# Earlier start of the adjacency prologue: reordered constant set-up on GpSimd, later waits for x and the gate biases, and renamed or pruned semaphores

A Trainium2 kernel in raw Bass, reviewed for correctness before it was run.

## The reference

~~~python
import numpy as np
import jax
import jax.numpy as jnp
def _softmax(x, axis=-1):
    return jax.nn.softmax(x, axis=axis)
def _gelu(x):
    return jax.nn.gelu(x, approximate=True)
def _silu(x):
    return jax.nn.silu(x)
def _sigmoid(x):
    return jax.nn.sigmoid(x)
def _layernorm(x, axis=-1, eps=1e-05):
    m = jnp.mean(x, axis=axis, keepdims=True)
    v = jnp.var(x, axis=axis, keepdims=True)
    return (x - m) / jnp.sqrt(v + eps)
def _scatter_add(tgt, idx, src, axis=0):
    return tgt.at[idx].add(src)
def _segment_sum(src, seg, n):
    return jax.ops.segment_sum(src, seg, n)
kernel_name = 'mk_adj_preln_d2_adj_r2_e2e5a5'
def setup_inputs(seed: int=0):
    np.random.seed(seed)
    _w = jnp.asarray
    def _rec_inputs():
        import jax
        import jax.numpy as jnp
        _gk = jax.random.key(seed)
        x = -0.0003929 + 0.9999 * jax.random.normal(jax.random.fold_in(_gk, 1), (32, 256, 128), jnp.float32)
        _a = jax.random.bernoulli(jax.random.fold_in(_gk, 2), 0.015625, (256, 256))
        _a = jnp.logical_or(_a, jnp.swapaxes(_a, -1, -2))
        _a = jnp.logical_or(_a, jnp.eye(256, dtype=bool))
        _af = _a.astype(jnp.float32)
        _d = jnp.maximum(_af.sum(-1), 1.0) ** (-0.5)
        _af = _af * _d[..., :, None] * _d[..., None, :]
        adj = _af
        return (x, adj)
    x, adj = _rec_inputs()
    def _L0_gnn_setup():
        import jax, jax.numpy as jnp
        import numpy as np
        B, N, D_IN, HID, D_OUT = (64, 512, 128, 128, 128)
        key = jax.random.key(seed)
        kf, ka, kw1, kw2 = jax.random.split(key, 4)
        features = jax.random.normal(kf, (B, N, D_IN), dtype=jnp.float32)
        A = jax.random.uniform(ka, (N, N), dtype=jnp.float32)
        A = 0.5 * (A + A.T)
        lim1 = float(np.sqrt(6.0 / (D_IN + HID)))
        lim2 = float(np.sqrt(6.0 / (HID + D_OUT)))
        W1 = jax.random.uniform(kw1, (D_IN, HID), minval=-lim1, maxval=lim1, dtype=jnp.float32)
        b1 = jnp.zeros((HID,), jnp.float32)
        W2 = jax.random.uniform(kw2, (HID, D_OUT), minval=-lim2, maxval=lim2, dtype=jnp.float32)
        b2 = jnp.zeros((D_OUT,), jnp.float32)
        return {'features': features, 'A': A, 'W1': W1, 'b1': b1, 'W2': W2, 'b2': b2}
    _L0_gnn_all = _L0_gnn_setup()
    _L0_gnn_in = {k: v for k, v in _L0_gnn_all.items() if k in ('W1', 'b1', 'W2', 'b2')}
    del _L0_gnn_all
    def _L1_gnn_setup():
        import jax, jax.numpy as jnp
        import numpy as np
        B, T, D, H = (64, 1024, 128, 128)
        MAX_SKIP = 4
        def _lstm_last(Wih, Whh, bih, bhh, xs):
            N, _, Hd = xs.shape
            bias = bih + bhh
            def step(carry, x_t):
                h, c = carry
                g = x_t @ Wih.T + h @ Whh.T + bias
                i, f, gg, o = jnp.split(g, 4, axis=-1)
                c = jax.nn.sigmoid(f) * c + jax.nn.sigmoid(i) * jnp.tanh(gg)
                h = jax.nn.sigmoid(o) * jnp.tanh(c)
                return ((h, c), None)
            init = (jnp.zeros((N, Hd), xs.dtype), jnp.zeros((N, Hd), xs.dtype))
            (h_last, _), _ = jax.lax.scan(step, init, jnp.swapaxes(xs, 0, 1))
            return h_last
        key = jax.random.key(seed)
        ks = jax.random.split(key, 8)
        s = 0.05
        x = jax.random.normal(ks[0], (B, T, D), jnp.float32)
        adj = jax.random.uniform(ks[1], (T, T), jnp.float32) / T
        Wg0 = jax.random.normal(ks[2], (D, H), jnp.float32) * s
        bg0 = jnp.zeros((H,), jnp.float32)
        Wg1 = jax.random.normal(ks[3], (H, H), jnp.float32) * s
        bg1 = jnp.zeros((H,), jnp.float32)
        Wih = jax.random.normal(ks[4], (MAX_SKIP, 4 * H, H), jnp.float32) * s
        Whh = jax.random.normal(ks[5], (MAX_SKIP, 4 * H, H), jnp.float32) * s
        bih = jax.random.normal(ks[6], (MAX_SKIP, 4 * H), jnp.float32) * s
        bhh = jax.random.normal(ks[7], (MAX_SKIP, 4 * H), jnp.float32) * s
        return dict(x=x, adj=adj, Wg0=Wg0, bg0=bg0, Wg1=Wg1, bg1=bg1, Wih=Wih, Whh=Whh, bih=bih, bhh=bhh)
    _L1_gnn_all = _L1_gnn_setup()
    _L1_gnn_in = {k: v for k, v in _L1_gnn_all.items() if k in ('Wg0', 'bg0', 'Wg1', 'bg1', 'Wih', 'Whh', 'bih', 'bhh')}
    del _L1_gnn_all
    return {'x': x, 'adj': adj, 'L0_gnn_W1': _L0_gnn_in['W1'], 'L0_gnn_b1': _L0_gnn_in['b1'], 'L0_gnn_W2': _L0_gnn_in['W2'], 'L0_gnn_b2': _L0_gnn_in['b2'], 'L1_gnn_Wg0': _L1_gnn_in['Wg0'], 'L1_gnn_bg0': _L1_gnn_in['bg0'], 'L1_gnn_Wg1': _L1_gnn_in['Wg1'], 'L1_gnn_bg1': _L1_gnn_in['bg1'], 'L1_gnn_Wih': _L1_gnn_in['Wih'], 'L1_gnn_Whh': _L1_gnn_in['Whh'], 'L1_gnn_bih': _L1_gnn_in['bih'], 'L1_gnn_bhh': _L1_gnn_in['bhh']}
def reference(x, adj, L0_gnn_W1, L0_gnn_b1, L0_gnn_W2, L0_gnn_b2, L1_gnn_Wg0, L1_gnn_bg0, L1_gnn_Wg1, L1_gnn_bg1, L1_gnn_Wih, L1_gnn_Whh, L1_gnn_bih, L1_gnn_bhh):
    import jax
    import jax.numpy as jnp
    def _L0_gnn_ref(features, A, W1, b1, W2, b2):
        import jax, jax.numpy as jnp
        import numpy as np
        B, N, D_IN, HID, D_OUT = (64, 512, 128, 128, 128)
        deg = jnp.sum(A, axis=0) + jnp.sum(A, axis=1) - jnp.diagonal(A)
        d_inv_sqrt = jnp.where(deg > 0, jax.lax.rsqrt(deg), 0.0)
        L = jnp.diag(deg) - A
        L_norm = d_inv_sqrt[:, None] * L * d_inv_sqrt[None, :]
        _, U = jnp.linalg.eigh(L_norm)
        agg = jnp.einsum('mn,bnd->bmd', U.T, features)
        h = jax.nn.relu(agg @ W1 + b1)
        out = h @ W2 + b2
        return jnp.einsum('nm,bmd->bnd', U, out)
    def _L1_gnn_ref(x, adj, Wg0, bg0, Wg1, bg1, Wih, Whh, bih, bhh):
        import jax, jax.numpy as jnp
        import numpy as np
        B, T, D, H = (64, 1024, 128, 128)
        MAX_SKIP = 4
        def _lstm_last(Wih, Whh, bih, bhh, xs):
            N, _, Hd = xs.shape
            bias = bih + bhh
            def step(carry, x_t):
                h, c = carry
                g = x_t @ Wih.T + h @ Whh.T + bias
                i, f, gg, o = jnp.split(g, 4, axis=-1)
                c = jax.nn.sigmoid(f) * c + jax.nn.sigmoid(i) * jnp.tanh(gg)
                h = jax.nn.sigmoid(o) * jnp.tanh(c)
                return ((h, c), None)
            init = (jnp.zeros((N, Hd), xs.dtype), jnp.zeros((N, Hd), xs.dtype))
            (h_last, _), _ = jax.lax.scan(step, init, jnp.swapaxes(xs, 0, 1))
            return h_last
        h = jax.nn.relu(jnp.einsum('ts,bsh->bth', adj, x @ Wg0 + bg0))
        h = jax.nn.relu(jnp.einsum('ts,bsh->bth', adj, h @ Wg1 + bg1))
        Bv, Tv, Hd = h.shape
        for p in range(1, MAX_SKIP + 1):
            nw = Tv // p
            wins = h[:, :nw * p, :].reshape(Bv * nw, p, Hd)
            last = _lstm_last(Wih[p - 1], Whh[p - 1], bih[p - 1], bhh[p - 1], wins)
            idx = jnp.arange(nw) * p + (p - 1)
            h = h.at[:, idx, :].set(last.reshape(Bv, nw, Hd))
        return h
    h = jnp.maximum(_layernorm(x, axis=-1), 0.0)
    x = x + _L0_gnn_ref(h, adj, L0_gnn_W1, L0_gnn_b1, L0_gnn_W2, L0_gnn_b2)
    h = jnp.maximum(_layernorm(x, axis=-1), 0.0)
    x = x + _L1_gnn_ref(h, adj, L1_gnn_Wg0, L1_gnn_bg0, L1_gnn_Wg1, L1_gnn_bg1, L1_gnn_Wih, L1_gnn_Whh, L1_gnn_bih, L1_gnn_bhh)
    return x
_drawn_inputs = setup_inputs
def setup_inputs(seed=0):
    import zlib
    import numpy as np
    out = dict(_drawn_inputs(seed))
    spreads = {'L0_gnn_b1': (0.0, 0.1),
     'L0_gnn_b2': (0.0, 0.1),
     'L1_gnn_bg0': (0.0, 0.8),
     'L1_gnn_bg1': (0.0, 0.8)}
    factors = {'L1_gnn_Wg0': 8.0,
     'L1_gnn_Wg1': 8.0,
     'L1_gnn_Wih': 7.944,
     'L1_gnn_Whh': 8.0,
     'L1_gnn_bih': 3.172,
     'L1_gnn_bhh': 3.219}
    for name, (base, spread) in spreads.items():
        noise = np.random.default_rng([zlib.crc32(name.encode()), seed]).standard_normal(out[name].shape)
        drawn = base * np.exp(spread * noise) if base else spread * noise
        out[name] = jnp.asarray(drawn.astype(out[name].dtype))
    for name, factor in factors.items():
        out[name] = (out[name] * factor).astype(out[name].dtype)
    return out
~~~

## The kernel before

This version passed the check below.

Parts that the change does not touch are left out, as marked.

~~~python
from contextlib import ExitStack
import concourse.bass as bass
from concourse import mybir
F32 = mybir.dt.float32
BF16 = mybir.dt.bfloat16
ALU = mybir.AluOpType
ACT = mybir.ActivationFunctionType
AX = mybir.AxisListType
P = 128
TINY = 1e-30
E2_MIN = 1e-20
BIG = 1e15
MINOR_MIN = 1e-25
EPS = 1e-5
N_SKIP = 4
GATE = {"i": 0, "f": 1, "g": 2, "o": 3}
def gnn_kernel(nc, x, adj, W1, b1, W2, b2, Wg0, bg0, Wg1, bg1, Wih, Whh, bih, bhh, out):
    BATCH, N, D = x.shape
    NB = N // P
    K = N - 1
    WIDE_STEPS = P - 1
    CH = 16
    STEPS = N // 2
    ROWS = P // 2
    LANES = N // ROWS
    NCH = STEPS // CH
    WIDTH = (64, 128, 64)
    PTS = max(WIDTH)
    FINE = PTS // LANES
    SPAN = 4.0
    SWEEPS = len(WIDTH)
    CUTS = N // 16 - 1
    PAIRS = BATCH // 2
    GROUPS = BATCH // 4
    SLOTS = 4
    UNITS = [(1, 0, 0), (1, 0, 1)] + [(p, t, None) for p in range(2, N_SKIP + 1) for t in range(p)]
    assert D == P and NB == 2
    with ExitStack() as ctx:
        def sb(name, shape, dt=F32):
            return ctx.enter_context(nc.sbuf_tensor(name, shape, dt))
        def sem(name):
            return ctx.enter_context(nc.semaphore(name))
        bank = [ctx.enter_context(nc.psum_tensor(f"bank{i}", [P, 512], F32)) for i in range(8)]
# ... lines 44 to 49 left out
        X = sb("X", [P, NB, BATCH, D])
        H = sb("H", [P, NB, BATCH, D])
        O = sb("O", [P, NB, BATCH, D])
# ... lines 53 to 62 left out
        A = sb("A", [P, NB, N]); V = sb("V", [P, NB, N]); tmp = sb("tmp", [P, NB, N])
# ... lines 64 to 74 left out
        RT = sb("RT", [P, NB, N]); MT = sb("MT", [P, NB, N]); Rm = sb("Rm", [P, NB, N])
        o_rows = O[:].rearrange("p b a d -> p (b a d)").rearrange("p (r n) -> p r n", n=N)
        RVT, QT, Yn, IP = (o_rows[:, i:i + 2] for i in (24, 26, 28, 30))
        dbc = sb("dbc", [P, N]); ne2 = sb("ne2", [P, N + 1])
        gl = sb("gl", [P, N]); gh = sb("gh", [P, N]); off = sb("off", [P, N]); bnd = sb("bnd", [P, 8])
        lam = sb("lam", [P, PTS]); pa = sb("pa", [P, PTS]); pm = sb("pm", [P, PTS]); pr = sb("pr", [P, PTS])
        sgn = sb("sgn", [P, CH + 1, PTS], BF16); chg = sb("chg", [P, CH, PTS], BF16)
        S65 = sb("S65", [P, PTS + 1])
        poly = o_rows[:, 0:9].rearrange("p r (i w) -> p (r i) w", w=PTS)
        ind0, ind1 = (o_rows[:, i:i + 2].rearrange("p r n -> p (r n)") for i in (10, 12))
        down = o_rows[:, 14:15].rearrange("p r (i w) -> p (r i) w", w=PTS)
        mid = o_rows[:, 15:18].rearrange("p r (i w) -> p (r i) w", w=PTS)
        cnt = sb("cnt", [P, LANES]); lo = sb("lo", [P, LANES]); junk3 = sb("junk3", [P, LANES, 64]); lamj = sb("lamj", [P, 2])
        dl4, q4, r4, gam, delta, aa, bb, zl, zr = (o_rows[:, i:j] for i, j in (
# ... lines 89 to 103 left out
        HT = O[:].rearrange("p b a d -> p (b a d)").rearrange("p (a n) -> p a n", n=N)
        h_rows = H[:].rearrange("p b a d -> p (b a d)").rearrange("p (r n) -> p r n", n=N)
        gates = h_rows[:, 0:4 * SLOTS].rearrange("p (q g) n -> p q g n", g=4)
        cell, hst, ig, tc = (h_rows[:, (4 + i) * SLOTS:(5 + i) * SLOTS] for i in range(4))
        S = {n: sem(n) for n in """x_in adj_in w_in b_in lw_in consts dve_link colsum deg_rdy root0 diag_rdy drow_rdy lap_rdy
            lt_rdy adjT_rdy adjT_cp wlt_ps wlt_cp biases
            x_ready xrow_act xrow_dve sigma_ready root_ready vrow_ready half_ready beta_ready g1_ready g2_ready c_ready y_ready
            p_ready vel_ready cols_ready half_upd t1_ready t0_ready low_upd y01_ready y0_ready sigt_ready pool_link ncv_ready pm_ready pvc_ready ncp_ready prow_ready dot_ready u_ready upd
            ln_stats ln_root ln_rstd ln_norm ln_relu
            wy_act wy_pool wy_pe d_rows d_rdy poly_half sgn_ready chg_ready sweep_ps sweep_used ends_in ends_ps down_cp loc_in loc_ps sgn_carry
            z_norm z_root z_signed zt_ps zt_cp u_ps u_cp
            hT_ps hT_cp hw_ps hw_cp l0_agg l0_hid l0_hids l0_o l0_os l0_y l0_x ln2_stats ln2_root ln2_norm ln2_relu
            l1_agg l1_aggs l1_y l1_ys l1_agg2 l1_agg2s l1_z l1_zs bgm_ps
            gate_ps gate_act cell_rdy tanh_rdy h_rdy ig_rdy fc_rdy tr_ps out_add out_dma""".split()}
        block = ctx.enter_context(nc.Block())
        def halves(t):
            return t.rearrange("p (b n) -> p b n", b=NB)
        def unit(u):
            gr, r = divmod(u, len(UNITS) * SLOTS)
            i, q = divmod(r, SLOTS)
# ... lines 124 to 130 left out
        def _(sp):
            sp.dma_start(adj_sb[:], adj.rearrange("(b p) n -> p b n", p=P)).then_inc(S["adj_in"], 16)
            xv = x.rearrange("a (b p) d -> p b a d", p=P)
            for b in range(NB):
                sp.dma_start(X[:, b], xv[:, b]).then_inc(S["x_in"], 16)
            for t, w in ((W1s, W1), (W2s, W2), (Wg0s, Wg0), (Wg1s, Wg1)):
                sp.dma_start(t[:], w).then_inc(S["w_in"], 16)
            for i, w in enumerate((Wih, Whh)):
                sp.dma_start(Wl[:, i], w.rearrange("k (g p) d -> p k g d", p=P)).then_inc(S["lw_in"], 16)
            with nc.allow_non_contiguous_dma(reason="bias columns"):
                for i, w in enumerate((b1, bg1)):
                    sp.dma_start(bias_col[:, i:i + 1], w.rearrange("(p o) -> p o", o=1)).then_inc(S["b_in"], 16)
                for i, w in enumerate((b2, bg0)):
                    sp.dma_start(bias_row[:, i, :], w.rearrange("(o d) -> o d", o=1)).then_inc(S["b_in"], 16)
                sp.dma_start(bg1row[:], bg1.rearrange("(o d) -> o d", o=1)).then_inc(S["b_in"], 16)
                for i, w in enumerate((bih, bhh)):
                    sp.dma_start(gate_in[:, i], w.rearrange("k (g p) -> p k g", p=P)).then_inc(S["b_in"], 16)
            ov = out.rearrange("a (b p) d -> p b a d", p=P)
            for c in range(PAIRS):
                sp.wait_ge(S["out_add"], c + 1)
                for b in range(NB):
                    sp.dma_start(ov[:, b, 2 * c:2 * c + 2], X[:, b, 2 * c:2 * c + 2]).then_inc(S["out_dma"], 16)
            sp.wait_ge(S["out_dma"], 16 * NB * PAIRS)
        @block.gpsimd
        def _(pool):
            g = nc.gpsimd
            for t, val in ((ident, 0.0), (below, 1.0), (ones, 1.0), (V, 0.0), (negbeta, 0.0), (cc, 1.0), (sgn, 1.0)):
                g.memset(t[:], val).then_inc(S["consts"], 1)
            g.iota(fine[:], pattern=[[1, FINE]], base=0, channel_multiplier=0, allow_small_or_imprecise_dtypes=True).then_inc(S["consts"], 1)
            g.iota(tau_row[:], pattern=[[2 * ROWS, LANES], [0, 2], [2, ROWS]], base=1 - N, channel_multiplier=0, allow_small_or_imprecise_dtypes=True).then_inc(S["consts"], 1)
            for i, o in enumerate((0, ROWS)):
                pool.wait_ge(S["consts"], 9 + 2 * i)
                g.iota(grid[o:o + ROWS], pattern=[[1, WIDTH[0]]], base=0, channel_multiplier=WIDTH[0], allow_small_or_imprecise_dtypes=True).then_inc(S["consts"], 1)
                pool.wait_ge(S["consts"], 10 + 2 * i)
                g.iota(tau_col[o:o + ROWS], pattern=[[2 * ROWS, LANES]], base=1 - N, channel_multiplier=2, allow_small_or_imprecise_dtypes=True).then_inc(S["consts"], 1)
            pool.wait_ge(S["consts"], 13)
            g.affine_select(out=ident[:], in_=ident[:], compare_op=ALU.not_equal, fill=1.0, base=0,
                            pattern=[[P, NB], [-1, N]], channel_multiplier=1).then_inc(S["consts"], 1)
            g.affine_select(out=below[:], in_=below[:], compare_op=ALU.is_gt, fill=0.0, base=0,
                            pattern=[[P, NB], [-1, N]], channel_multiplier=1).then_inc(S["consts"], 1)
            pool.wait_ge(S["consts"], 15)
            for o in range(2):
                for i in range(2):
                    g.tensor_copy(sel[:, o, i], ident[:, 0, o * ROWS:(o + 1) * ROWS]).then_inc(S["consts"], 1)
            pool.wait_ge(S["consts"], 19)
            g.tensor_tensor(fold[:], sel[:, 0], sel[:, 1], ALU.add).then_inc(S["consts"], 1)
            pool.wait_ge(S["b_in"], 16 * 7)
            g.tensor_tensor(gate_b[:], gate_in[:, 0], gate_in[:, 1], ALU.add).then_inc(S["biases"], 1)
            for k in range(K):
                c0 = k + 1
                b0 = 0 if k < P - 1 else 1
                nb, c, vrow = negbeta[:, k:k + 1], cc[:, k:k + 1], vrow2[:, k % 2]
                if k:
                    pool.wait_ge(S["upd"], k)
                else:
                    pool.wait_ge(S["half_upd"], 1)
                if k + 1 < K:
                    g.tensor_tensor(t0[:, b0:2], A[:, b0:2, c0:c0 + 1], below[:, b0:2, c0:c0 + 1], ALU.mult).then_inc(S["t0_ready"], 1)
                pool.wait_ge(S["sigma_ready"], k + 1)
                g.tensor_scalar(sigt[:], sigma[:], TINY, None, ALU.max).then_inc(S["sigt_ready"], 1)
                pool.wait_ge(S["beta_ready"], k + 1)
                g.tensor_scalar(vt[:, b0:2], ident[:, b0:2, c0:c0 + 1], nb, None, ALU.mult).then_inc(S["pool_link"], 1)
                pool.wait_ge(S["pool_link"], 2 * k + 1)
                g.tensor_tensor(V[:, b0:2, k:k + 1], vt[:, b0:2], xcol[:, b0:2], ALU.add).then_inc(S["pool_link"], 1)
                pool.wait_ge(S["p_ready"], k + 1)
                g.tensor_tensor(pm1[:, b0:2], pcol[:, b0:2, 0], below[:, b0:2, c0], ALU.mult).then_inc(S["pm_ready"], 1)
                pool.wait_ge(S["pm_ready"], k + 1)
                pool.wait_ge(S["vel_ready"], k + 1)
                pool.wait_ge(S["c_ready"], k + 1)
                g.tensor_scalar(pvc[:, b0:2], pm1[:, b0:2], vrow[:, c0:c0 + 1], c, ALU.mult, ALU.mult).then_inc(S["pvc_ready"], 1)
                pool.wait_ge(S["pvc_ready"], k + 1)
                g.tensor_tensor(t1[:, b0:2, 0], t0[:, b0:2, 0], pvc[:, b0:2], ALU.subtract).then_inc(S["t1_ready"], 1)
            def wy(i):
                act, me = S["wy_act"], S["wy_pool"]
# ... lines 205 to 209 left out
                elif i == 1:
                    pool.wait_ge(act, 2)
                    g.affine_select(out=Pm[:], in_=Gs[:], compare_op=ALU.is_gt, fill=0.0, base=0,
                                    pattern=[[-P, NB], [1, N]], channel_multiplier=-1).then_inc(me, 1)
                elif i == 2:
                    pool.wait_ge(act, 4)
                    g.tensor_tensor(RT[:], ident[:], PmT[:], ALU.subtract).then_inc(me, 1)
                    g.tensor_tensor(MT[:], ident[:], PmT[:], ALU.add).then_inc(me, 1)
                elif i < 17 and i % 2 == 1:
                    r = (i - 3) // 2
                    pool.wait_ge(act, 5 + 3 * r)
                    g.tensor_tensor(IP[:], ident[:], Pm[:], ALU.add).then_inc(me, 1)
                elif i == 18:
                    pool.wait_ge(act, 27)
                    g.tensor_tensor(Yn[:], Yn[:], ident[:], ALU.add).then_inc(me, 1)
                    pool.wait_ge(me, 12)
                    g.tensor_tensor(Yn[:], Yn[:], ident[:], ALU.add).then_inc(me, 1)
                elif i == 21:
                    pool.wait_ge(act, 30)
                    g.tensor_tensor(QT[:], QT[:], ident[:], ALU.add).then_inc(me, 1)
            wy(0)
            for b in range(NB):
                pool.wait_ge(S["ln_norm"], BATCH * (b + 1))
                g.tensor_scalar(H[:, b], H[:, b], 0.0, None, ALU.max).then_inc(S["ln_relu"], 1)
            for s in range(SWEEPS):
                w = WIDTH[s]
                for c in range(NCH):
                    u = s * NCH + c
                    for h in range(2):
# ... lines 239 to 241 left out
                        o = 8 * h
                        g.tensor_tensor(chg[:, o:o + 8, 0:w], sgn[:, o + 1:o + 9, 0:w], sgn[:, o:o + 8, 0:w], ALU.mult).then_inc(S["chg_ready"], 1)
                    pool.wait_ge(S["chg_ready"], 2 * u + 2)
                    if c + 1 < NCH:
                        g.tensor_copy(sgn[:, 0], sgn[:, CH]).then_inc(S["sgn_carry"], 1)
                    else:
                        g.memset(sgn[:, 0], 1.0).then_inc(S["sgn_carry"], 1)
                    if u + 1 <= 21:
                        wy(u + 1)
        @block.scalar
        def _(act):
# ... lines 253 to 257 left out
            for k in range(K):
                c0 = k + 1
                vrow = vrow2[:, k % 2]
                act.wait_ge(S["xrow_act"], k + 1)
                a(junk[:, c0:N], bank[3][:, c0:N], ACT.Square, accum_out=sigma[:]).then_inc(S["sigma_ready"], 1)
                act.wait_ge(S["sigma_ready"], k + 1)
                a(root[:], sigma[:], ACT.Sqrt).then_inc(S["root_ready"], 1)
                a(vrow[:, c0:N], bank[3][:, c0:N], ACT.Copy).then_inc(S["vrow_ready"], 1)
# ... lines 266 to 359 left out
            for u in range(total + 1):
                if u < total:
                    gr, (p, t, part), q = unit(u)
                    n = 256 if p == 1 else 2 * (N // p)
                    act.wait_ge(S["gate_ps"], u + 1)
                    if u >= SLOTS:
                        act.wait_ge(S["h_rdy"], u + 1 - SLOTS)
                    for gt, fn in (("f", ACT.Sigmoid), ("i", ACT.Sigmoid), ("g", ACT.Tanh), ("o", ACT.Sigmoid)):
                        if gt == "f" and t == 0:
                            continue
                        i = GATE[gt]
                        ins = a(gates[:, q, i, 0:n], bank[2 * q + i // 2][:, 256 * (i % 2):256 * (i % 2) + n], fn,
                                bias=gate_b[:, p - 1, i:i + 1])
                    ins.then_inc(S["gate_act"], 1)
                if u:
                    gr, (p, t, part), q = unit(u - 1)
                    n = 256 if p == 1 else 2 * (N // p)
                    act.wait_ge(S["cell_rdy"], u)
                    a(tc[:, q, 0:n], cell[:, q, 0:n], ACT.Tanh).then_inc(S["tanh_rdy"], 1)
        @block.tensor
        def _(pe):
# ... lines 381 to 387 left out
            def tr256(dst, src):
                for b in range(NB):
                    for j in range(NB):
                        last = nc.tensor.transpose(bank[dst][:, j * N + b * P:j * N + (b + 1) * P], src[:, b, j * P:(j + 1) * P], idf)
                return last
            pe.wait_ge(S["adj_in"], 16)
            pe.wait_ge(S["consts"], 20)
            tr256(6, adj_sb).then_inc(S["adjT_rdy"], 1)
            for j in range(NB):
                for b in range(NB):
                    last = mm(bank[0][:, j:j + 1], adj_sb[:, b, j * P:(j + 1) * P], ones[:, 0:1], start=(b == 0), stop=(b == 1))
            last.then_inc(S["colsum"], 1)
            pe.wait_ge(S["diag_rdy"], 1)
# ... lines 401 to 405 left out
            for k in range(K):
                bl = (0, 1) if k < P - 1 else (1,)
                pe.wait_ge(S["x_ready"], k + 1)
                to = ((3, "xrow_act"), (4, "xrow_dve"))
                for dst, s_ in (to[::-1] if k < WIDE_STEPS else to):
# ... lines 411 to 413 left out
                if k < P - 1:
                    if k:
                        pe.wait_ge(S["low_upd"], k)
                    mm(bank[6][:, 0:1], A[:, 1, 0:P], xcol[:, 1, :], start=True, stop=True).then_inc(S["y01_ready"], 1)
                pe.wait_ge(S["p_ready"], k + 1)
                for b in bl:
                    last = nc.tensor.transpose(bank[5][:, b * P:(b + 1) * P], pcol[:, b, :].to_broadcast([P, P]), idf)
                last.then_inc(S["prow_ready"], 1)
            pe.wait_ge(S["d_rows"], 1)
            for b in range(NB):
                last = mm(bank[5][:, 0:N], ones[:], tmp[:, b, :], start=(b == 0), stop=(b == 1))
            last.then_inc(S["d_rdy"], 1)
            def wy(i):
                act, pool, me = S["wy_act"], S["wy_pool"], S["wy_pe"]
                if i == 1:
# ... lines 429 to 460 left out
            for s in range(SWEEPS):
                w = WIDTH[s]
                for c in range(NCH):
# ... lines 464 to 476 left out
                    if c == 0 and s:
                        pe.wait_ge(S["sweep_used"], s)
                    for h in range(2):
                        pe.wait_ge(S["chg_ready"], 2 * u + h + 1)
# ... lines 481 to 485 left out
                for o in range(2):
                    last = mm(bank[6 + o][:, 0:2 * w], sel[:, o].rearrange("p a r -> p (a r)"), poly[:, 0:2, 0:w], start=True, stop=True)
                last.then_inc(S["ends_ps"], 1)
                if s == 0:
                    pe.wait_ge(S["loc_in"], 1)
                    for j in range(LANES):
                        mm(bank[7][:, j * P:j * P + w + 1], ind0[0:ROWS, j * P:(j + 1) * P], S65[0:ROWS, 0:w + 1], start=True, stop=True)
                        last = mm(bank[7][:, j * P + w + 1:j * P + w + 2], ind1[0:ROWS, j * P:(j + 1) * P], ones[0:ROWS, 0:1], start=True, stop=True)
                    last.then_inc(S["loc_ps"], 1)
            pe.wait_ge(S["ln_relu"], 2)
            pe.wait_ge(S["wy_act"], 30)
            pe.wait_ge(S["wlt_cp"], 8)
            pe.wait_ge(S["w_in"], 64)
            for c in range(PAIRS + 1):
                if c < PAIRS:
                    if c >= 2:
                        pe.wait_ge(S["hT_cp"], c - 1)
                    for j in range(4):
                        last = nc.tensor.transpose(bank[2 + c % 2][:, j * P:(j + 1) * P], H[:, j % 2, 2 * c + j // 2, :], idf)
                    last.then_inc(S["hT_ps"], 1)
                if c >= 1:
                    e = c - 1
                    pe.wait_ge(S["hT_cp"], e + 1)
                    if e >= 2:
                        pe.wait_ge(S["hw_cp"], e - 1)
                    for j in range(4):
                        last = mm(bank[4 + e % 2][:, j * P:(j + 1) * P], aggs[:, e % 2, j * P:(j + 1) * P], W1s[:], start=True, stop=True)
                    last.then_inc(S["hw_ps"], 1)
            pe.wait_ge(S["hw_cp"], PAIRS)
            pe.wait_ge(S["w_in"], 64)
            pe.wait_ge(S["b_in"], 16 * 7)
            pe.wait_ge(S["down_cp"], SWEEPS)
            mm(bank[6][:, 0:D], ones[0:1, :], bias_row[:, 0, :], start=True, stop=True)
            for b in range(NB):
                last = mm(bank[6][0:1, N:2 * N], ones[:, 0:1], adjT[:, b, :], start=(b == 0), stop=(b == 1))
            last.then_inc(S["bgm_ps"], 1)
            pe.wait_ge(S["biases"], 2)
            for b in range(NB):
                mm(bank[5][:, b * P:(b + 1) * P], rowsum_T[:, b * P:(b + 1) * P], bias_row[:, 1, :], start=True, stop=True)
# ... lines 525 to 541 left out
            for c in range(PAIRS + 2):
# ... lines 543 to 546 left out
                if 1 <= c <= PAIRS:
                    e = c - 1
                    pe.wait_ge(S["l0_hids"], e + 1)
                    if e >= 2:
                        pe.wait_ge(S["l0_os"], e - 1)
                    for j in range(4):
                        last = mm(bank[4 + e % 2][:, j * P:(j + 1) * P], hid[:, e % 2, j * P:(j + 1) * P], W2s[:], start=True, stop=True)
                    last.then_inc(S["l0_o"], 1)
                if c >= 3 and c % 2:
                    gr = (c - 3) // 2
                    pe.wait_ge(S["u_cp"], 2)
                    pe.wait_ge(S["l0_os"], 2 * gr + 2)
                    for b in range(NB):
                        i = NB * gr + b
                        if i >= 2:
                            pe.wait_ge(S["l0_y"], i - 1)
                        for m in range(NB):
                            last = mm(bank[6 + i % 2][:], UT[:, m, b * P:(b + 1) * P], O[:, m, 4 * gr:4 * gr + 4, :], start=(m == 0), stop=(m == 1))
                        last.then_inc(S["l0_x"], 1)
            for c in range(PAIRS + 1):
                if c < PAIRS:
                    pe.wait_ge(S["ln2_relu"], c + 1)
                    if c >= 2:
                        pe.wait_ge(S["l1_aggs"], c - 1)
                    aggregate(c % 2, c, adjT).then_inc(S["l1_agg"], 1)
                if c >= 1:
                    e = c - 1
                    pe.wait_ge(S["l1_aggs"], e + 1)
                    if e >= 2:
                        pe.wait_ge(S["l1_ys"], e - 1)
                    for j in range(4):
                        last = mm(bank[2 + e % 2][:, j * P:(j + 1) * P], aggs[:, e % 2, j * P:(j + 1) * P], Wg0s[:], start=True, stop=True)
                    last.then_inc(S["l0_agg"], 1)
            for c in range(PAIRS + 1):
                if c < PAIRS:
                    pe.wait_ge(S["l1_y"], c + 1)
                    if c >= 2:
                        pe.wait_ge(S["l1_agg2s"], c - 1)
                    aggregate(4 + c % 2, c, adjT).then_inc(S["l1_agg2"], 1)
                if c >= 1:
                    e = c - 1
                    pe.wait_ge(S["l1_agg2s"], e + 1)
                    if e >= 2:
                        pe.wait_ge(S["l1_zs"], e - 1)
                    mm(bank[6 + e % 2][:], Wg1s[:], aggs[:, e % 2], start=True, stop=True).then_inc(S["l0_hid"], 1)
            pe.wait_ge(S["wlt_cp"], 8)
            u = 0
            for gr in range(PAIRS // SLOTS):
                for (p, t, part) in UNITS:
                    for q in range(SLOTS):
                        c = SLOTS * gr + q
# ... lines 598 to 600 left out
                        else:
                            pe.wait_ge(S["gate_act"], u + 1 - SLOTS)
                            if not (p == 1 and part == 0):
                                pe.wait_ge(S["h_rdy"], u + 1 - SLOTS)
                        for gt in ("f", "i", "g", "o"):
                            if gt == "f" and t == 0:
# ... lines 607 to 610 left out
                            if t:
                                last = mm(dst, WlT[:, 1, p - 1, i, :], hst[:, q, 0:n], start=False, stop=True)
                        last.then_inc(S["gate_ps"], 1)
                        u += 1
            for c in range(PAIRS):
                pe.wait_ge(S["h_rdy"], len(UNITS) * PAIRS)
                if c >= 2:
                    pe.wait_ge(S["out_add"], c - 1)
                for a_ in range(2):
                    for b in range(NB):
                        last = nc.tensor.transpose(bank[c % 2][:, (b * 2 + a_) * P:(b * 2 + a_ + 1) * P], HT[:, 2 * c + a_, b * P:(b + 1) * P], idf)
                last.then_inc(S["tr_ps"], 1)
        @block.vector
        def _(dve):
# ... lines 625 to 629 left out
                dve.wait_ge(S["dve_link"], n_link[0])
            def mark(ins):
                n_link[0] += 1
                return ins.then_inc(S["dve_link"], 1)
            tt, ts, stt = v.tensor_tensor, v.tensor_scalar, v.scalar_tensor_tensor
            dve.wait_ge(S["adj_in"], 16)
            dve.wait_ge(S["consts"], 20)
            link(v.tensor_reduce(rs[:], adj_sb[:], AX.X, ALU.add))
            link(tt(tmp[:], adj_sb[:], ident[:], ALU.mult))
            link(v.tensor_reduce(dg[:], tmp[:], AX.X, ALU.add))
            link(tt(rs[:], rs[:], dg[:], ALU.subtract))
            dve.wait_ge(S["colsum"], 1)
            link(tt(deg[:], rs[:], bank[0][:, 0:2], ALU.add))
# ... lines 643 to 655 left out
                ins = stt(out=A[:, b], in0=A[:, b], scalar=dinv[:, b:b + 1], in1=drow[:], op0=ALU.mult, op1=ALU.mult)
            ins.then_inc(S["lap_rdy"], 1)
            dve.wait_ge(S["lt_rdy"], 1)
            link(tt(A[:], A[:], halves(bank[2][:]), ALU.add))
            ts(A[:], A[:], 0.5, None, ALU.mult).then_inc(S["half_upd"], 1)
            dve.wait_ge(S["half_upd"], 1)
            dve.wait_ge(S["x_in"], 32)
            NORM_AT = P
            def norm1(k, h):
                n = 2 * (k - NORM_AT) + h
                b, i = divmod(n % (NB * BATCH), BATCH)
                if n < 0:
                    return
                if n < 64:
                    v.bn_stats(stats[:, b, i, :], X[:, b, i, :])
                elif n < 128:
                    ins = v.bn_aggr(mv[:, b, i, :], stats[:, b, i, :])
                    if n == 127:
                        link(ins)
                        ts(mv[:, :, :, 1], mv[:, :, :, 1], EPS, None, ALU.add).then_inc(S["ln_stats"], 1)
# ... lines 676 to 678 left out
                elif 140 <= n < 204:
# ... lines 680 to 682 left out
                    ts(H[:, b, i], X[:, b, i], mv[:, b, i, 0:1], stats[:, b, i, 0:1], ALU.subtract, ALU.mult).then_inc(S["ln_norm"], 1)
            tt(xcol[:], A[:, :, 0:1], below[:, :, 0:1], ALU.mult).then_inc(S["x_ready"], 1)
            for k in range(K):
                c0 = k + 1
# ... lines 687 to 690 left out
                norm1(k, 0)
                dve.wait_ge(S["xrow_dve"], k + 1)
                ts(half[:], xr[:, c0:c0 + 1], 0.0, 0.5, ALU.is_ge, ALU.subtract).then_inc(S["half_ready"], 1)
                if k:
                    dve.wait_ge(S["upd"], k)
                for b in bl:
                    e = P if b == 0 else N
                    ins = v.tensor_tensor_reduce(out=junk2[:, b, c0:e], in0=A[:, b, c0:e], in1=xr[:, c0:e], scale=1.0, scalar=0.0,
                                                 op0=ALU.mult, op1=ALU.add, accum_out=y[:, b:b + 1])
                    ins.then_inc(S["y_ready"], 1)
                    if b == (1 if k < WIDE_STEPS else b0):
                        dve.wait_ge(S["root_ready"], k + 1)
# ... lines 703 to 787 left out
            for s in range(SWEEPS):
# ... lines 789 to 833 left out
                link(stt(out=m4, in0=m0, scalar=e2mid[:], in1=m1, op0=ALU.mult, op1=ALU.add))
                link(tt(m0, m4, m2, ALU.mult))
                link(ts(m1, m0, 0.0, 2.0, ALU.is_gt, ALU.mult))
                link(ts(m2, m3, 0.0, 2.0, ALU.is_gt, ALU.mult))
                link(tt(m3, m1, m2, ALU.subtract))
                dve.wait_ge(S["sweep_ps"], 2 * (s + 1) * NCH)
                v.tensor_reduce(S65[:, 0:w], bank[0][:].rearrange("p (g i) -> p i g", i=w), AX.X, ALU.add).then_inc(S["sweep_used"], 1)
                dve.wait_ge(S["sweep_used"], s + 1)
                link(tt(S65[:, 0:w], S65[:, 0:w], m3, ALU.add))
                if s == 0:
                    link(v.memset(S65[:, w:w + 1], 1.0))
                    tau = tau_row[:].rearrange("p q a r -> p (q a r)")
                    link(ts(ind1, tau, S65[:, w - 1:w], None, ALU.is_gt))
                    link(ts(ind0, tau, S65[:, 0:1], None, ALU.is_gt))
                    tt(ind0, ind0, ind1, ALU.subtract).then_inc(S["loc_in"], 1)
                    dve.wait_ge(S["loc_ps"], 1)
                    for j in range(LANES):
                        link(ts(junk3[:, j], bank[7][:, j * P:j * P + w], tau_col[:, j:j + 1], None, ALU.is_lt, ALU.add, accum_out=cnt[:, j:j + 1]))
                        link(tt(cnt[:, j:j + 1], cnt[:, j:j + 1], bank[7][:, j * P + w:j * P + w + 1], ALU.mult))
                        link(stt(out=cnt[:, j:j + 1], in0=bank[7][:, j * P + w + 1:j * P + w + 2], scalar=float(w), in1=cnt[:, j:j + 1], op0=ALU.mult, op1=ALU.add))
                else:
                    for j in range(LANES):
                        link(ts(junk3[:, j, 0:f], S65[:, j * f:(j + 1) * f], tau_col[:, j:j + 1], None, ALU.is_lt, ALU.add, accum_out=cnt[:, j:j + 1]))
                link(ts(cnt[:], cnt[:], -1.0, 0.0, ALU.add, ALU.max))
                base = bnd[:, 3:4].to_broadcast([P, LANES]) if s == 0 else lo[:]
                link(stt(out=lo[:], in0=cnt[:], scalar=step, in1=base, op0=ALU.mult, op1=ALU.add))
            half_step = bnd[:, 6:7]
            link(ts(half_step, step, 0.5, None, ALU.mult))
            for o in range(2):
# ... lines 863 to 976 left out
            def norm2(gr):
                dve.wait_ge(S["ln2_root"], gr + 1)
                link(v.reciprocal(stats2[:, :, 4 * gr:4 * gr + 4, 0], rstd2[:, :, 4 * gr:4 * gr + 4]))
                for i in range(4 * gr, 4 * gr + 4):
                    for b in range(NB):
                        ins = ts(H[:, b, i], X[:, b, i], mv2[:, b, i, 0:1], stats2[:, b, i, 0:1], ALU.subtract, ALU.mult)
                    if i % 2:
                        ins.then_inc(S["ln2_norm"], 1)
            for c in range(1, PAIRS + 2):
                if c <= PAIRS:
                    e = c - 1
                    dve.wait_ge(S["l0_o"], e + 1)
                    tt(O[:, :, 2 * e:2 * e + 2, :], bank[4 + e % 2][:].rearrange("p (a b d) -> p b a d", a=2, b=NB),
                       b2bc[:].unsqueeze(1).unsqueeze(1).to_broadcast([P, NB, 2, D]), ALU.add).then_inc(S["l0_os"], 1)
                if c >= 3 and c % 2:
                    gr = (c - 3) // 2
                    for b in range(NB):
                        i = NB * gr + b
                        dve.wait_ge(S["l0_x"], i + 1)
                        xs = X[:, b, 4 * gr:4 * gr + 4, :]
                        tt(xs, xs, bank[6 + i % 2][:].rearrange("p (a d) -> p a d", a=4), ALU.add).then_inc(S["l0_y"], 1)
                    if gr:
                        norm2(gr - 1)
                    dve.wait_ge(S["l0_y"], NB * (gr + 1))
                    mine = [(b, i) for b in range(NB) for i in range(4 * gr, 4 * gr + 4)]
                    for b, i in mine:
                        ins = v.bn_stats(stats2[:, b, i, :], X[:, b, i, :])
                    link(ins)
                    for b, i in mine:
                        ins = v.bn_aggr(mv2[:, b, i, :], stats2[:, b, i, :])
                    link(ins)
                    ts(mv2[:, :, 4 * gr:4 * gr + 4, 1], mv2[:, :, 4 * gr:4 * gr + 4, 1], EPS, None, ALU.add).then_inc(S["ln2_stats"], 1)
            norm2(GROUPS - 1)
            for e in range(PAIRS):
                dve.wait_ge(S["l0_agg"], PAIRS + e + 1)
                tt(H[:, :, 2 * e:2 * e + 2, :], bank[2 + e % 2][:].rearrange("p (a b d) -> p b a d", a=2, b=NB),
                   bg0m[:].unsqueeze(2).to_broadcast([P, NB, 2, D]), ALU.add).then_inc(S["l1_ys"], 1)
            for e in range(PAIRS):
                dve.wait_ge(S["l0_hid"], e + 1)
                tt(HT[:, 2 * e:2 * e + 2, :], bank[6 + e % 2][:].rearrange("p (a n) -> p a n", a=2),
                   bg1m[:].unsqueeze(1).to_broadcast([P, 2, N]), ALU.add).then_inc(S["l1_zs"], 1)
            def hidden(w):
                gr, (p, t, part), q = unit(w)
                n = 256 if p == 1 else 2 * (N // p)
                dve.wait_ge(S["tanh_rdy"], w + 1)
                if t == p - 1:
                    dst = window(SLOTS * gr + q, p, t, part)
# ... lines 1024 to 1026 left out
                tt(dst, gates[:, q, 3, 0:n].rearrange("p (a w) -> p a w", a=a2), tc[:, q, 0:n].rearrange("p (a w) -> p a w", a=a2),
                   ALU.mult).then_inc(S["h_rdy"], 1)
            n_ig = 0
            total = len(UNITS) * PAIRS
            for u in range(total + 1):
                if u < total:
                    gr, (p, t, part), q = unit(u)
                    n = 256 if p == 1 else 2 * (N // p)
                    dve.wait_ge(S["gate_act"], u + 1)
                    i_, f_, g__, c_ = gates[:, q, 0, 0:n], gates[:, q, 1, 0:n], gates[:, q, 2, 0:n], cell[:, q, 0:n]
                    if t == 0:
                        tt(c_, i_, g__, ALU.mult).then_inc(S["cell_rdy"], 1)
                    else:
                        n_ig += 1
                        tt(ig[:, q, 0:n], i_, g__, ALU.mult)
                        tt(c_, f_, c_, ALU.mult).then_inc(S["ig_rdy"], 1)
                        dve.wait_ge(S["ig_rdy"], n_ig)
                        tt(c_, c_, ig[:, q, 0:n], ALU.add).then_inc(S["cell_rdy"], 1)
                if u:
                    hidden(u - 1)
# ... lines 1047 to 1050 left out
_INS = ['x', 'adj', 'L0_gnn_W1', 'L0_gnn_b1', 'L0_gnn_W2', 'L0_gnn_b2', 'L1_gnn_Wg0', 'L1_gnn_bg0', 'L1_gnn_Wg1', 'L1_gnn_bg1',
        'L1_gnn_Wih', 'L1_gnn_Whh', 'L1_gnn_bih', 'L1_gnn_bhh']
def kernel(**inputs):
# ... lines 1054 to 1058 left out
    for name in _INS:
        a = np.ascontiguousarray(inputs[name])
        arrays[f"in_{name}"] = a
        args.append(nc.dram_tensor(f"in_{name}", a.shape, mybir.dt.from_np(a.dtype), kind="ExternalInput").ap())
    args.append(nc.dram_tensor("out_0", inputs["x"].shape, F32, kind="ExternalOutput").ap())
# ... lines 1064 to 1067 left out
~~~

## The change

The change lets the Tensor and Vector engines begin the Laplacian set-up once `ident`, `ones` and `below` exist, so they no longer wait for all twenty constants. GpSimd builds those three first. The wait for the rest moves to just before the Householder loop on the Vector engine and just after it on the Tensor engine. The wait for `x` moves to its first reader inside `norm1`, and the gate-bias add moves off the path ahead of the loop. The layer-1 matmuls get their own semaphores `l1_y_ps` and `l1_z_ps`, unused semaphores go, and `S65` becomes `shift_sum`.

~~~diff
--- before.py
+++ after.py
@@ -78,9 +78,9 @@
         dbc = sb("dbc", [P, N]); ne2 = sb("ne2", [P, N + 1])
         gl = sb("gl", [P, N]); gh = sb("gh", [P, N]); off = sb("off", [P, N]); bnd = sb("bnd", [P, 8])
         lam = sb("lam", [P, PTS]); pa = sb("pa", [P, PTS]); pm = sb("pm", [P, PTS]); pr = sb("pr", [P, PTS])
         sgn = sb("sgn", [P, CH + 1, PTS], BF16); chg = sb("chg", [P, CH, PTS], BF16)
-        S65 = sb("S65", [P, PTS + 1])
+        shift_sum = sb("shift_sum", [P, PTS + 1])
         poly = o_rows[:, 0:9].rearrange("p r (i w) -> p (r i) w", w=PTS)
         ind0, ind1 = (o_rows[:, i:i + 2].rearrange("p r n -> p (r n)") for i in (10, 12))
         down = o_rows[:, 14:15].rearrange("p r (i w) -> p (r i) w", w=PTS)
         mid = o_rows[:, 15:18].rearrange("p r (i w) -> p (r i) w", w=PTS)
@@ -106,16 +106,16 @@
         gates = h_rows[:, 0:4 * SLOTS].rearrange("p (q g) n -> p q g n", g=4)
         cell, hst, ig, tc = (h_rows[:, (4 + i) * SLOTS:(5 + i) * SLOTS] for i in range(4))
         S = {n: sem(n) for n in """x_in adj_in w_in b_in lw_in consts dve_link colsum deg_rdy root0 diag_rdy drow_rdy lap_rdy
             lt_rdy adjT_rdy adjT_cp wlt_ps wlt_cp biases
-            x_ready xrow_act xrow_dve sigma_ready root_ready vrow_ready half_ready beta_ready g1_ready g2_ready c_ready y_ready
-            p_ready vel_ready cols_ready half_upd t1_ready t0_ready low_upd y01_ready y0_ready sigt_ready pool_link ncv_ready pm_ready pvc_ready ncp_ready prow_ready dot_ready u_ready upd
+            x_ready xrow_act xrow_dve sigma_ready root_ready vrow_ready half_ready beta_ready g1_ready c_ready y_ready
+            p_ready vel_ready half_upd t1_ready t0_ready low_upd y01_ready y0_ready sigt_ready pool_link ncv_ready pm_ready pvc_ready ncp_ready prow_ready dot_ready u_ready upd
             ln_stats ln_root ln_rstd ln_norm ln_relu
             wy_act wy_pool wy_pe d_rows d_rdy poly_half sgn_ready chg_ready sweep_ps sweep_used ends_in ends_ps down_cp loc_in loc_ps sgn_carry
             z_norm z_root z_signed zt_ps zt_cp u_ps u_cp
-            hT_ps hT_cp hw_ps hw_cp l0_agg l0_hid l0_hids l0_o l0_os l0_y l0_x ln2_stats ln2_root ln2_norm ln2_relu
+            hT_ps hT_cp hw_ps hw_cp l0_agg l0_hids l1_y_ps l1_z_ps l0_o l0_os l0_y l0_x ln2_stats ln2_root ln2_norm ln2_relu
             l1_agg l1_aggs l1_y l1_ys l1_agg2 l1_agg2s l1_z l1_zs bgm_ps
-            gate_ps gate_act cell_rdy tanh_rdy h_rdy ig_rdy fc_rdy tr_ps out_add out_dma""".split()}
+            gate_ps gate_act cell_rdy tanh_rdy h_rdy ig_rdy tr_ps out_add out_dma""".split()}
         block = ctx.enter_context(nc.Block())
         def halves(t):
             return t.rearrange("p (b n) -> p b n", b=NB)
         def unit(u):
@@ -153,30 +153,30 @@
             sp.wait_ge(S["out_dma"], 16 * NB * PAIRS)
         @block.gpsimd
         def _(pool):
             g = nc.gpsimd
-            for t, val in ((ident, 0.0), (below, 1.0), (ones, 1.0), (V, 0.0), (negbeta, 0.0), (cc, 1.0), (sgn, 1.0)):
+            for t, val in ((ident, 0.0), (ones, 1.0), (below, 1.0)):
+                g.memset(t[:], val).then_inc(S["consts"], 1)
+            pool.wait_ge(S["consts"], 3)
+            g.affine_select(out=ident[:], in_=ident[:], compare_op=ALU.not_equal, fill=1.0, base=0,
+                            pattern=[[P, NB], [-1, N]], channel_multiplier=1).then_inc(S["consts"], 1)
+            g.affine_select(out=below[:], in_=below[:], compare_op=ALU.is_gt, fill=0.0, base=0,
+                            pattern=[[P, NB], [-1, N]], channel_multiplier=1).then_inc(S["consts"], 1)
+            for t, val in ((negbeta, 0.0), (cc, 1.0), (V, 0.0), (sgn, 1.0)):
                 g.memset(t[:], val).then_inc(S["consts"], 1)
             g.iota(fine[:], pattern=[[1, FINE]], base=0, channel_multiplier=0, allow_small_or_imprecise_dtypes=True).then_inc(S["consts"], 1)
             g.iota(tau_row[:], pattern=[[2 * ROWS, LANES], [0, 2], [2, ROWS]], base=1 - N, channel_multiplier=0, allow_small_or_imprecise_dtypes=True).then_inc(S["consts"], 1)
             for i, o in enumerate((0, ROWS)):
-                pool.wait_ge(S["consts"], 9 + 2 * i)
+                pool.wait_ge(S["consts"], 11 + 2 * i)
                 g.iota(grid[o:o + ROWS], pattern=[[1, WIDTH[0]]], base=0, channel_multiplier=WIDTH[0], allow_small_or_imprecise_dtypes=True).then_inc(S["consts"], 1)
-                pool.wait_ge(S["consts"], 10 + 2 * i)
+                pool.wait_ge(S["consts"], 12 + 2 * i)
                 g.iota(tau_col[o:o + ROWS], pattern=[[2 * ROWS, LANES]], base=1 - N, channel_multiplier=2, allow_small_or_imprecise_dtypes=True).then_inc(S["consts"], 1)
-            pool.wait_ge(S["consts"], 13)
-            g.affine_select(out=ident[:], in_=ident[:], compare_op=ALU.not_equal, fill=1.0, base=0,
-                            pattern=[[P, NB], [-1, N]], channel_multiplier=1).then_inc(S["consts"], 1)
-            g.affine_select(out=below[:], in_=below[:], compare_op=ALU.is_gt, fill=0.0, base=0,
-                            pattern=[[P, NB], [-1, N]], channel_multiplier=1).then_inc(S["consts"], 1)
             pool.wait_ge(S["consts"], 15)
             for o in range(2):
                 for i in range(2):
                     g.tensor_copy(sel[:, o, i], ident[:, 0, o * ROWS:(o + 1) * ROWS]).then_inc(S["consts"], 1)
             pool.wait_ge(S["consts"], 19)
             g.tensor_tensor(fold[:], sel[:, 0], sel[:, 1], ALU.add).then_inc(S["consts"], 1)
-            pool.wait_ge(S["b_in"], 16 * 7)
-            g.tensor_tensor(gate_b[:], gate_in[:, 0], gate_in[:, 1], ALU.add).then_inc(S["biases"], 1)
             for k in range(K):
                 c0 = k + 1
                 b0 = 0 if k < P - 1 else 1
                 nb, c, vrow = negbeta[:, k:k + 1], cc[:, k:k + 1], vrow2[:, k % 2]
@@ -227,8 +227,10 @@
                 elif i == 21:
                     pool.wait_ge(act, 30)
                     g.tensor_tensor(QT[:], QT[:], ident[:], ALU.add).then_inc(me, 1)
             wy(0)
+            pool.wait_ge(S["b_in"], 16 * 7)
+            g.tensor_tensor(gate_b[:], gate_in[:, 0], gate_in[:, 1], ALU.add).then_inc(S["biases"], 1)
             for b in range(NB):
                 pool.wait_ge(S["ln_norm"], BATCH * (b + 1))
                 g.tensor_scalar(H[:, b], H[:, b], 0.0, None, ALU.max).then_inc(S["ln_relu"], 1)
             for s in range(SWEEPS):
@@ -390,9 +392,9 @@
                     for j in range(NB):
                         last = nc.tensor.transpose(bank[dst][:, j * N + b * P:j * N + (b + 1) * P], src[:, b, j * P:(j + 1) * P], idf)
                 return last
             pe.wait_ge(S["adj_in"], 16)
-            pe.wait_ge(S["consts"], 20)
+            pe.wait_ge(S["consts"], 5)
             tr256(6, adj_sb).then_inc(S["adjT_rdy"], 1)
             for j in range(NB):
                 for b in range(NB):
                     last = mm(bank[0][:, j:j + 1], adj_sb[:, b, j * P:(j + 1) * P], ones[:, 0:1], start=(b == 0), stop=(b == 1))
@@ -418,8 +420,9 @@
                 pe.wait_ge(S["p_ready"], k + 1)
                 for b in bl:
                     last = nc.tensor.transpose(bank[5][:, b * P:(b + 1) * P], pcol[:, b, :].to_broadcast([P, P]), idf)
                 last.then_inc(S["prow_ready"], 1)
+            pe.wait_ge(S["consts"], 20)
             pe.wait_ge(S["d_rows"], 1)
             for b in range(NB):
                 last = mm(bank[5][:, 0:N], ones[:], tmp[:, b, :], start=(b == 0), stop=(b == 1))
             last.then_inc(S["d_rdy"], 1)
@@ -488,9 +491,9 @@
                 last.then_inc(S["ends_ps"], 1)
                 if s == 0:
                     pe.wait_ge(S["loc_in"], 1)
                     for j in range(LANES):
-                        mm(bank[7][:, j * P:j * P + w + 1], ind0[0:ROWS, j * P:(j + 1) * P], S65[0:ROWS, 0:w + 1], start=True, stop=True)
+                        mm(bank[7][:, j * P:j * P + w + 1], ind0[0:ROWS, j * P:(j + 1) * P], shift_sum[0:ROWS, 0:w + 1], start=True, stop=True)
                         last = mm(bank[7][:, j * P + w + 1:j * P + w + 2], ind1[0:ROWS, j * P:(j + 1) * P], ones[0:ROWS, 0:1], start=True, stop=True)
                     last.then_inc(S["loc_ps"], 1)
             pe.wait_ge(S["ln_relu"], 2)
             pe.wait_ge(S["wy_act"], 30)
@@ -575,9 +578,9 @@
                     if e >= 2:
                         pe.wait_ge(S["l1_ys"], e - 1)
                     for j in range(4):
                         last = mm(bank[2 + e % 2][:, j * P:(j + 1) * P], aggs[:, e % 2, j * P:(j + 1) * P], Wg0s[:], start=True, stop=True)
-                    last.then_inc(S["l0_agg"], 1)
+                    last.then_inc(S["l1_y_ps"], 1)
             for c in range(PAIRS + 1):
                 if c < PAIRS:
                     pe.wait_ge(S["l1_y"], c + 1)
                     if c >= 2:
@@ -587,9 +590,9 @@
                     e = c - 1
                     pe.wait_ge(S["l1_agg2s"], e + 1)
                     if e >= 2:
                         pe.wait_ge(S["l1_zs"], e - 1)
-                    mm(bank[6 + e % 2][:], Wg1s[:], aggs[:, e % 2], start=True, stop=True).then_inc(S["l0_hid"], 1)
+                    mm(bank[6 + e % 2][:], Wg1s[:], aggs[:, e % 2], start=True, stop=True).then_inc(S["l1_z_ps"], 1)
             pe.wait_ge(S["wlt_cp"], 8)
             u = 0
             for gr in range(PAIRS // SLOTS):
                 for (p, t, part) in UNITS:
@@ -632,9 +635,9 @@
                 n_link[0] += 1
                 return ins.then_inc(S["dve_link"], 1)
             tt, ts, stt = v.tensor_tensor, v.tensor_scalar, v.scalar_tensor_tensor
             dve.wait_ge(S["adj_in"], 16)
-            dve.wait_ge(S["consts"], 20)
+            dve.wait_ge(S["consts"], 5)
             link(v.tensor_reduce(rs[:], adj_sb[:], AX.X, ALU.add))
             link(tt(tmp[:], adj_sb[:], ident[:], ALU.mult))
             link(v.tensor_reduce(dg[:], tmp[:], AX.X, ALU.add))
             link(tt(rs[:], rs[:], dg[:], ALU.subtract))
@@ -658,15 +661,17 @@
             dve.wait_ge(S["lt_rdy"], 1)
             link(tt(A[:], A[:], halves(bank[2][:]), ALU.add))
             ts(A[:], A[:], 0.5, None, ALU.mult).then_inc(S["half_upd"], 1)
             dve.wait_ge(S["half_upd"], 1)
-            dve.wait_ge(S["x_in"], 32)
+            dve.wait_ge(S["consts"], 20)
             NORM_AT = P
             def norm1(k, h):
                 n = 2 * (k - NORM_AT) + h
                 b, i = divmod(n % (NB * BATCH), BATCH)
                 if n < 0:
                     return
+                if n == 0:
+                    dve.wait_ge(S["x_in"], 32)
                 if n < 64:
                     v.bn_stats(stats[:, b, i, :], X[:, b, i, :])
                 elif n < 128:
                     ins = v.bn_aggr(mv[:, b, i, :], stats[:, b, i, :])
@@ -836,25 +841,25 @@
                 link(ts(m1, m0, 0.0, 2.0, ALU.is_gt, ALU.mult))
                 link(ts(m2, m3, 0.0, 2.0, ALU.is_gt, ALU.mult))
                 link(tt(m3, m1, m2, ALU.subtract))
                 dve.wait_ge(S["sweep_ps"], 2 * (s + 1) * NCH)
-                v.tensor_reduce(S65[:, 0:w], bank[0][:].rearrange("p (g i) -> p i g", i=w), AX.X, ALU.add).then_inc(S["sweep_used"], 1)
+                v.tensor_reduce(shift_sum[:, 0:w], bank[0][:].rearrange("p (g i) -> p i g", i=w), AX.X, ALU.add).then_inc(S["sweep_used"], 1)
                 dve.wait_ge(S["sweep_used"], s + 1)
-                link(tt(S65[:, 0:w], S65[:, 0:w], m3, ALU.add))
+                link(tt(shift_sum[:, 0:w], shift_sum[:, 0:w], m3, ALU.add))
                 if s == 0:
-                    link(v.memset(S65[:, w:w + 1], 1.0))
+                    link(v.memset(shift_sum[:, w:w + 1], 1.0))
                     tau = tau_row[:].rearrange("p q a r -> p (q a r)")
-                    link(ts(ind1, tau, S65[:, w - 1:w], None, ALU.is_gt))
-                    link(ts(ind0, tau, S65[:, 0:1], None, ALU.is_gt))
+                    link(ts(ind1, tau, shift_sum[:, w - 1:w], None, ALU.is_gt))
+                    link(ts(ind0, tau, shift_sum[:, 0:1], None, ALU.is_gt))
                     tt(ind0, ind0, ind1, ALU.subtract).then_inc(S["loc_in"], 1)
                     dve.wait_ge(S["loc_ps"], 1)
                     for j in range(LANES):
                         link(ts(junk3[:, j], bank[7][:, j * P:j * P + w], tau_col[:, j:j + 1], None, ALU.is_lt, ALU.add, accum_out=cnt[:, j:j + 1]))
                         link(tt(cnt[:, j:j + 1], cnt[:, j:j + 1], bank[7][:, j * P + w:j * P + w + 1], ALU.mult))
                         link(stt(out=cnt[:, j:j + 1], in0=bank[7][:, j * P + w + 1:j * P + w + 2], scalar=float(w), in1=cnt[:, j:j + 1], op0=ALU.mult, op1=ALU.add))
                 else:
                     for j in range(LANES):
-                        link(ts(junk3[:, j, 0:f], S65[:, j * f:(j + 1) * f], tau_col[:, j:j + 1], None, ALU.is_lt, ALU.add, accum_out=cnt[:, j:j + 1]))
+                        link(ts(junk3[:, j, 0:f], shift_sum[:, j * f:(j + 1) * f], tau_col[:, j:j + 1], None, ALU.is_lt, ALU.add, accum_out=cnt[:, j:j + 1]))
                 link(ts(cnt[:], cnt[:], -1.0, 0.0, ALU.add, ALU.max))
                 base = bnd[:, 3:4].to_broadcast([P, LANES]) if s == 0 else lo[:]
                 link(stt(out=lo[:], in0=cnt[:], scalar=step, in1=base, op0=ALU.mult, op1=ALU.add))
             half_step = bnd[:, 6:7]
@@ -1007,13 +1012,13 @@
                     link(ins)
                     ts(mv2[:, :, 4 * gr:4 * gr + 4, 1], mv2[:, :, 4 * gr:4 * gr + 4, 1], EPS, None, ALU.add).then_inc(S["ln2_stats"], 1)
             norm2(GROUPS - 1)
             for e in range(PAIRS):
-                dve.wait_ge(S["l0_agg"], PAIRS + e + 1)
+                dve.wait_ge(S["l1_y_ps"], e + 1)
                 tt(H[:, :, 2 * e:2 * e + 2, :], bank[2 + e % 2][:].rearrange("p (a b d) -> p b a d", a=2, b=NB),
                    bg0m[:].unsqueeze(2).to_broadcast([P, NB, 2, D]), ALU.add).then_inc(S["l1_ys"], 1)
             for e in range(PAIRS):
-                dve.wait_ge(S["l0_hid"], e + 1)
+                dve.wait_ge(S["l1_z_ps"], e + 1)
                 tt(HT[:, 2 * e:2 * e + 2, :], bank[6 + e % 2][:].rearrange("p (a n) -> p a n", a=2),
                    bg1m[:].unsqueeze(1).to_broadcast([P, 2, N]), ALU.add).then_inc(S["l1_zs"], 1)
             def hidden(w):
                 gr, (p, t, part), q = unit(w)
~~~

## The check

The check is the build for the chip, then a run in the instruction-level simulator with its race detector on. The run must end, and the outputs must be finite and agree with the reference within bounds. The ways it can end:

A. it passes
B. a data race: two accesses to the same memory (SBUF, PSUM or DRAM) that nothing orders, a PSUM bank conflict among them
C. a semaphore race: a wait that different increments can meet, or an increment or clear that is not ordered with a wait and can change what the wait sees
D. deadlock or hang: instructions wait on each other for ever, whether the build finds the cycle, the simulator stops, or the run times out
E. NaN or inf turns up in an output or on the way
F. wrong values: finite, but they differ from the reference by more than the check allows
G. a read of memory that was never written or still holds another tile's data, or an access out of bounds
H. the build refuses the kernel: no space, an operand or instruction that the hardware rules do not allow, or a check of the builder such as low-precision accumulation
I. the chip stops the program with an error

## The review, before the run

**`consts`, recounted.** Three memsets give 1–3 and the two `affine_select`s give 4 and 5. The memsets of `negbeta`, `cc`, `V` and `sgn` give 6–9, and the iotas of `fine` and `tau_row` give 10 and 11.
- The `grid`/`tau_col` loop waits 11, 12, 13, 14 and produces 12–15.
- The four `sel` copies reach 19 and `fold` reaches 20.
- `pool.wait_ge(S["consts"], 3)` covers both memsets that are modified in place. The waits at 15 and 19 cover `ident` and `sel`.

**Waiting for 5 while 6 and beyond are in flight.** Only GpSimd increments `consts`, and its instructions complete in order, so the fifth increment is always the `below` select. The passing version already relied on this: the Tensor engine waits `chg_ready` at `2 * u + h + 1` while GpSimd may already be on the second half.

**What runs between 5 and 20.** The visible Tensor prologue uses `adj_sb`, `idf` and `ones`. The visible Vector prologue uses `adj_sb` and `ident`. All of these are finished by 5.
- `below` is first read on the Vector engine in `tt(xcol[:], ...)`, after the new wait for 20.
- That same instruction raises `x_ready`. Everything the Tensor engine does after `x_ready`, and everything ScalarE does after `xrow_act`, is therefore behind all the constants. This covers ScalarE's later writes to `sgn`; the Vector engine's later writes to `cc` and `negbeta` follow its own wait for 20.
- GpSimd's own reads of `below` and writes to `V` follow its wait for 19.
- `sel` and the other late constants are read on the Tensor engine after its second wait.

**`x_in`.** `norm1` reads `X` first at `n == 0`, which is k = 128, h = 0. For k < 128, `n` is negative and the function returns. The new wait sits before that first `bn_stats`. Two DMAs of 16 make 32. Later users of `X` come after `norm1`.

**`biases` and `gate_b`.** The seven bias DMAs give 112, so `pool.wait_ge(S["b_in"], 16 * 7)` can be met.
- The add now follows `wy(0)` and precedes both `ln_relu` increments.
- The Tensor engine waits `ln_relu` at 2 before it reaches `bgm_ps`, which feeds the copy behind the second `biases` increment. GpSimd's increment is still ordered first, and `pe.wait_ge(S["biases"], 2)` still needs both.
- Nothing in the loop or in `wy(0)` needs `gate_b`. Its reader is the LSTM on ScalarE, far later, so there is no cycle.

**`l1_y_ps`.** The Tensor engine raises it once for each e in 0..15, and the Vector engine waits `e + 1`. The old wait was `PAIRS + e + 1` on `l0_agg`, after 16 layer-0 increments, so the meaning is the same.
- Reuse of `aggs[:, c % 2]` needs no count on the old name. `aggregate(c)` is issued after the matmul of pair c−2, so `l1_agg` at c+1 already proves that read finished.
- Banks 2 and 3 are still guarded by `l1_ys` at `e - 1`.

**`l1_z_ps`.** It replaces `l0_hid` one for one. The old Vector wait counted from `e + 1`, so layer 0 never raised `l0_hid`. Banks 6 and 7 are still guarded by `l1_zs`.

**Renames and removals.** All visible uses of `S65` are replaced with the same shapes. `g2_ready`, `cols_ready` and `fc_rdy` have no visible user. A leftover use in an elided line would stop the build with a name or key error. The number of semaphores falls by two.

**Numerics, shapes and memory.** No arithmetic, operand shape or allocation size changes.

**Least trusted place.** The elided Vector and ScalarE prologue now runs beside the memsets of `V`, `cc`, `negbeta` and `sgn` and the iotas. It would race if it touched one of those or an alias. `V` and `sgn` are separate allocations. The visible prologue names (`rs`, `dg`, `deg`, `tmp`, `dinv`, `drow`, `A`) have nothing to do with the late constants. A stale ScalarE wait on `l0_agg` above 16 would hang, but the Tensor program order makes such a wait unnecessary.

Chances: A 0.91, B 0.03, C 0.015, D 0.015, E 0.005, F 0.005, G 0.005, H 0.01, I 0.005.

Forecast: A

## The result

The version passed the check.

## Which parts matter

Each of these was run through the same check:

- the change without its part at lines 157 to 178 (from `for t, val in ((ident, 0.0), (below, 1.0), (ones, 1.0), (V, 0.0), (neg`) of the kernel before: failed with a data race ("RaceCondition: Single-core race (core 0) / WRITE(ident) without proper synchronization with prior op READ(ident) which is DVE instruction #2, but this WRITE is only synchronized with DVE instructions through #0. / Prior Instruction I-12028 : DVE TensorTensor wait:S[dve_link]>=1 out=[dt.float32@tmp_set:[[512, 128], [1, 512]]] in=[dt.float32@adj_sb_set:[[512, 128], [1, 512]], dt.float32@ident_set:[[512, 128], [1, 512]]] op=AluOpType.mult  update:S[dve_link]++1")

## Why

**The early wait and the early build belong together.** In the changed GpSimd order the three memsets raise `consts` to 1–3. After `pool.wait_ge(S["consts"], 3)` the two `affine_select`s raise it to 4 and 5. A wait for 5 on the Tensor and Vector engines therefore means that `ident`, `ones` and `below` hold their final values. Of these three the visible prologue names only the first two, beside `idf`, whose definition is not printed.

The run with lines 157 to 178 left out decides this point. It kept the old GpSimd order together with the new `dve.wait_ge(S["consts"], 5)`. In the old order the fifth increment is the memset of `negbeta`, and the select that writes `ident` is the fourteenth. Nothing then ordered that select against `link(tt(tmp[:], adj_sb[:], ident[:], ALU.mult))`. The tool named this read and an unordered write of `ident`, which by the counts is the select: "WRITE(ident) without proper synchronization with prior op READ(ident) which is DVE instruction #2". By the code, such a read could also have met an `ident` still at its memset value of 0.0. The run stopped at the race and shows no values.

That run also brought the old `gate_b` add back beside the moved one. The reported race is on `ident`, so it says nothing about moving the add.

**The other fifteen increments.** Four memsets reach 9 and two iotas reach 11. The loop waits 11 to 14 and raises 12 to 15, the copies of `sel` reach 19 and `fold` reaches 20. The Vector engine waits for 20 before `tt(xcol[:], ...)`, the instruction that first raises `x_ready`. The Householder work on the Tensor engine starts from `x_ready`, and ScalarE's from `xrow_act` behind it, so both come after all the constants. Dropping that second wait would lose this chain (not run). The Tensor engine's own second wait stands before its visible uses of `sel`; whether it is needed was not run.

**`x_in`.** For k below 128 `norm1` returns before it touches `X`. At k = 128, h = 0, `n` is 0 and the wait for 32 precedes the first `bn_stats`. Two input DMAs of 16 supply exactly 32. A wait placed behind that first reader would leave it unordered with the load (not run).

**`gate_b`.** GpSimd adds it after `wy(0)` and raises `biases` once. The Tensor engine needs `pe.wait_ge(S["biases"], 2)` before the gate matmuls. In the code printed, ScalarE reads `gate_b` only after `act.wait_ge(S["gate_ps"], u + 1)`, so the read follows the add. The add's own wait is for input DMAs that depend on no compute engine. The visible wait for `biases` comes after the Tensor engine's wait for `ln_relu`, which GpSimd raises after `wy(0)` in both versions, so the printed code shows no new cycle.

**Renamed counts.** `l1_y_ps` rises once per pair, from 1 to 16, against waits of `e + 1`. Had the Vector engine kept the old form `PAIRS + e + 1`, its first wait would already ask for 17 of a semaphore that never passes 16, and the kernel would hang (not run). `l1_z_ps` replaces `l0_hid` one for one.

**What the evidence does not settle.** Only one part was left out in a run. The passing result covers the lines not printed as a whole, but it does not show which single wait in the rest of the change is indispensable.

## On a chip

The pass shows the ordering in the simulator; it does not show that the earlier start saves time on a chip, and nothing shown measures that. The Trainium skill, "GPSIMD Engine Reference", reports that consecutive Pool instructions are no barrier between the eight Q7 cores on silicon. In the code printed, the in-place selects and the copies into `sel` sit behind `consts` waits, while the Pool lines left out cannot be judged on this point.

## The review in hindsight

The forecast of A was right. The deciding step was the recount of `consts` in the new order, which showed that the fifth increment is the `below` select, followed by checking that the visible prologue needs nothing later. The run without the GpSimd reorder confirms that this pairing is needed. The review also put its least trust in this same stretch, the prologue running beside the unfinished constants, and the pass closed that doubt.

One point was left unsaid. For `gate_b` the review used "the LSTM on ScalarE, far later" to rule out a cycle, and did not show why the read follows the add. The order comes from `pe.wait_ge(S["biases"], 2)` ahead of the gate matmuls and `act.wait_ge(S["gate_ps"], u + 1)` ahead of the activations. The review quoted the first of these for another purpose and did not join the two.

## What to carry to other kernels

When a wait on a counting semaphore is lowered, check that one engine's compute instructions alone raise it, or that other waits order its increments, list the increments in that order and name the instruction behind the new number. Here 5 meant a finished `below` in the new order and no more than five memsets, the last of them of `negbeta`, in the old one, and that mismatch was a data race. Check buffers that are built in two steps, a memset and then an in-place select, against the second step. A lowered wait must not go in without the reorder that justifies it.
